# A change to a kernel

A Trainium2 kernel in raw Bass. Each change is traced through the code before it is run; then its result is given, and at the end why.

## The inputs

The reference program's inputs, by name, type and shape:

~~~text
x: float32 [4, 1024, 256]
ctx_1024: float32 [4, 64, 256]
L0_attn_W_qkv: float32 [256, 768]
L0_attn_b_qkv: float32 [768]
L0_attn_W_out: float32 [256, 256]
L0_attn_b_out: float32 [256]
L0_xattn_Wq: float32 [256, 256]
L0_xattn_bq: float32 [256]
L0_xattn_Wk: float32 [256, 256]
L0_xattn_bk: float32 [256]
L0_xattn_Wv: float32 [256, 256]
L0_xattn_bv: float32 [256]
L0_xattn_Wo: float32 [256, 256]
L0_xattn_bo: float32 [256]
L0_ffn_W_fc: float32 [1024, 256]
L0_ffn_ln_w: float32 [1024]
L0_ffn_ln_b: float32 [1024]
L0_ffn_W_proj: float32 [256, 1024]
~~~

## The kernel

This version passes the check below. Parts that the changes do not touch are left out, as marked.

~~~python
from contextlib import ExitStack
import concourse.bass as bass
from concourse import mybir
F32 = mybir.dt.float32
BF16 = mybir.dt.bfloat16
F32R = mybir.dt.float32r
ALU = mybir.AluOpType
ACT = mybir.ActivationFunctionType
AX = mybir.AxisListType
P = 128
B, S, E = 4, 1024, 256
H, D = 16, 16
CTX = 64
F = 1024
T = B * S
CH = 512
NCH = T // CH
BLK = CH // P
KT = E // P
HG = 4
NG = H // HG
GROUPS = B * NG
KB = S // P
QC = S // CH
MSLOTS = 66
UNITS = QC * KB
MAXT = UNITS * 4
SLOTS_Q = (0, 0, 1, 1, 0, 2)
SLOTS_K = (0, 1, 0, 1, 2, 0)
STACK = len(SLOTS_Q) * D
ROWS = STACK + 3
GROUP_LOADS = 16 * (2 * len(SLOTS_Q) + 1)
HT = F // P
# ... lines 34 to 46 stand in the diff
M_SLOTS = (41, 8)
def is_score(i):
    return any(s <= i < s + BLK for s in X_S)
def frees_before(i):
    return sum(1 for j in range(i % 4, i, 4) if not is_score(j))
X_USES = [frees_before(X_TILES + (r - X_TILES) % 4) for r in range(4)]
def free_count(c, i):
    return c * X_USES[i % 4] + frees_before(i) + X_BEFORE[i % 4]
def done_count(c, i):
    missing = sum(j <= i for j in X_OUT) if isinstance(c, int) and c == NCH - 1 else 0
    return X_TILES * c + i + 1 + len(X_OUT) - missing
def x1_count(c, k):
    r = X_OUT[k] % 4
    return c * X_USES[r] + X_BEFORE[r]
def build(nc, x, ctxT, wqkv, bqk, bv, wout, bout, wqT, bq2, wkT, bk2, wvT, bv2, woT, bo2,
          wfcT, lnw, lnb, wpT, ident_in, head_mask_in, half_mask_in, out):
    qk_scratch = nc.dram_tensor("qk_scratch", (3, 2 * E, T), BF16, kind="Internal").ap()
    v_scratch = nc.dram_tensor("v_scratch", (B, NG, P, KB, P), F32, kind="Internal").ap()
    m_scratch = nc.dram_tensor("m_scratch", (2 * GROUPS, 3, HG, CH), BF16, kind="Internal").ap()
    o_scratch = nc.dram_tensor("o_scratch", (NCH, E, CH), F32, kind="Internal").ap()
    s_scratch = nc.dram_tensor("s_scratch", (B, H, QC, CH), F32, kind="Internal").ap()
    r_scratch = nc.dram_tensor("r_scratch", (B, H, QC, CH), F32, kind="Internal").ap()
# ... lines 69 to 71 left out
    with ctx:
        def sb(name, shape, dt=F32, where=ctx):
            return where.enter_context(nc.sbuf_tensor(name, shape, dt))
        def sem(name):
            return ctx.enter_context(nc.semaphore(name))
        ps = ctx.enter_context(nc.psum_tensor("ps", [P, 8, 512], F32))
# ... lines 78 to 80 left out
        half_mask = sb("half_mask", [P, 2])
# ... lines 82 to 87 left out
        b_k2 = sb("b_k2", [P, 2])
        b_v2 = sb("b_v2", [P, E])
        b_o2 = sb("b_o2", [P, E])
        ln_w = sb("ln_w", [P, HT])
        ln_b = sb("ln_b", [P, HT])
        w_out = sb("w_out", [P, KT, E])
        w_q2 = sb("w_q2", [P, KT, E])
        w_o2 = sb("w_o2", [P, KT, E])
        t_fc = sb("t_fc", [P, KT, F])
        t_p = sb("t_p", [P, HT, E])
        b_f = sb("b_f", [P, E])
        s_c = sb("s_c", [P, B, SQ])
# ... lines 100 to 106 stand in the diff
        mv = sb("mv", [P, 2, BLK, 2])
        veps = sb("veps", [P, 2, BLK])
        rstd = sb("rstd", [P, 2, BLK])
        ab = ctx.enter_context(ExitStack())
        w_fc = sb("w_fc", [P, KT, F], F32, ab)
        w_p = sb("w_p", [P, HT, E], F32, ab)
        w_qkv = sb("w_qkv", [P, KT, 3 * E], F32, ab)
        w_k2 = sb("w_k2", [P, KT, E], F32, ab)
        w_v2 = sb("w_v2", [P, KT, E], F32, ab)
        ctx_dup = sb("ctx_dup", [P, KT, B, 2, CTX], F32, ab)
        v2b = sb("v2b", [P, E], F32, ab)
        xa = sb("xa", [P, BLK, E], F32, ab)
# ... lines 119 to 136 left out
        on_raw = sb("on_raw", [P, KT, CH])
        r_raw = sb("r_raw", [P, KT, CH])
        onT = sb("onT", [P, KT, CH])
        x_in = sb("x_in", [P, BLK, E])
        x_b = sb("x_b", [P, BLK, E])
        x1 = sb("x1", [P, BLK, E])
        x1_b = sb("x1_b", [P, BLK, E])
        x2 = sb("x2", [P, BLK, E])
        x2_f = sb("x2_f", [P, BLK, E])
        xn_1 = sb("xn_1", [P, BLK, E])
        xn_2 = sb("xn_2", [P, BLK, E])
        xn2T = sb("xn2T", [P, KT, CH])
# ... lines 149 to 161 stand in the diff
        fmv = sb("fmv", [P, 2, 2])
        fveps = sb("fveps", [P, 2])
        frstd = sb("frstd", [P, 2])
        xhat = sb("xhat", [P, BLK, F])
        fT = sb("fT", [P, 2, 2, CH])
        xo = sb("xo", [P, BLK, E])
        a_weights = sem("a_weights")
        c_weights = sem("c_weights")
        const_set = sem("const_set")
        ident_b_set = sem("ident_b_set")
        ones_set = sem("ones_set")
        abs_summed = sem("abs_summed")
# ... lines 174 to 191 left out
        prep_done = sem("prep_done")
# ... lines 193 to 204 left out
        o_copied = sem("o_copied")
        o_written = sem("o_written")
        on_loaded = sem("on_loaded")
        xc_loaded = sem("xc_loaded")
        s_loaded = sem("s_loaded")
        recip_done = sem("recip_done")
        r_written = sem("r_written")
        o_normed = sem("o_normed")
        xb_ready = sem("xb_ready")
        x1b_ready = sem("x1b_ready")
        kv_copied = sem("kv_copied")
# ... lines 216 to 222 stand in the diff
        fc_done = sem("fc_done")
        gelu_done = sem("gelu_done")
        fstats_done = sem("fstats_done")
        fmv_ready = sem("fmv_ready")
        fveps_done = sem("fveps_done")
        frstd_ready = sem("frstd_ready")
        xhat_done = sem("xhat_done")
        hT_done = sem("hT_done")
        xh_high = sem("xh_high")
        fh_ready = sem("fh_ready")
        ft_ready = sem("ft_ready")
# ... lines 234 to 238 left out
        def _(sp):
# ... lines 240 to 242 left out
            def phase_a(c, last):
# ... lines 244 to 254 left out
            with sp.Fori(1, NCH - 1) as c:
                phase_a(c, False)
            phase_a(NCH - 1, True)
            def load_group(b, g):
                for slots, base, dst in ((SLOTS_Q, 0, Qs[g]), (SLOTS_K, E, Ks[g])):
                    for i, part in enumerate(slots):
                        rows = qk_scratch[part, base + g * HG * D:base + (g + 1) * HG * D, bass.ts(b, S)]
                        sp.dma_start(dst[i * D:(i + 1) * D, :, :],
                                     rows.rearrange("(j d) t -> d j t", d=D)).then_inc(group_loaded[g], 16)
# ... lines 264 to 277 left out
            def o_write(G, b, g, qc):
                sp.wait_ge(o_copied, 2 * G + qc + 1)
                for j in range(HG):
                    rows = slice((g * HG + j) * D, (g * HG + j + 1) * D)
                    sp.dma_start(o_scratch[b * QC + qc, rows, :], ot[32 * j:32 * j + D, :]).then_inc(o_written, 16)
                sp.dma_start(s_scratch[b, g * HG:(g + 1) * HG, qc, :], ot[D:P:2 * D, :]).then_inc(o_written, 16)
            m_rows(0, 0, 0)
            def phase_b(b, last):
                for g in range(NG):
                    G = b * NG + g
                    if not last or g == 0:
                        sp.wait_ge(pv_done, UNITS * G)
                        load_group(b + (g + 3) // NG, (g + 3) % NG)
                    if last and g == 0:
                        sp.wait_ge(o_written, O_WRITES * 2 * NG * (B - 1))
                        for i in range(B - 1):
# ... lines 294 to 296 left out
                    if not (last and g == NG - 1):
# ... lines 298 to 300 left out
            with sp.Fori(1, B - 1) as b:
                phase_b(b, False)
            phase_b(B - 1, True)
            def load_o(b, qc):
                sp.dma_start(on_raw[:], o_scratch[b * QC + qc].rearrange("(k p) t -> p k t", p=P)).then_inc(on_loaded, 16)
                for k in range(KT):
                    sp.dma_start(r_raw[:, k, :], r_scratch[b, k * 8:(k + 1) * 8, qc, None, :].broadcast_to([8, D, CH])
# ... lines 308 to 311 left out
            for i in range(B - 1):
                r_write(i)
            sp.wait_ge(r_written, 16 * (B - 1))
            sp.wait_ge(prep_done, PREP_STEPS)
# ... lines 316 to 318 left out
            sp.dma_start(s_c[:, B - 1, :], sums(s_scratch, B - 1)).then_inc(s_loaded, 16)
# ... lines 320 to 322 left out
            def phase_c(c, b, qc, first=False, last=False):
                if not last:
                    sp.wait_ge(o_normed, c + 1)
                    load_o(b, qc)
                    sp.wait_ge(xb_ready, c + 1)
                    load_xc(c + 1)
                if not first:
                    write_out(c - 1)
            phase_c(0, 0, 1, first=True)
            sp.wait_ge(recip_done, 2)
            r_write(B - 1)
            sp.wait_ge(r_written, 16 * B)
            with sp.Fori(1, B) as b:
                phase_c(2 * b - 1, b, 0)
                phase_c(2 * b, b, 1)
            phase_c(NCH - 1, None, None, last=True)
# ... lines 339 to 341 left out
        def _(pool):
# ... lines 343 to 348 left out
            def make_rstd(n, par=0):
                pool.wait_ge(mv_ready, n + 1)
                pool.tensor_tensor(veps[:, par], mv[:, par, :, 1], eps[:], ALU.add).then_inc(veps_done, 1)
# ... lines 352 to 357 left out
            def phase_a(c, last=False):
                part3(c, 0)
                if not last:
                    make_rstd(c + 1)
                part3(c, 1)
                if not last:
# ... lines 364 to 376 left out
            with pool.Fori(1, NCH - 2) as c:
# ... lines 378 to 380 left out
            def f_rstd(c, blk):
                n = BLK * c + blk
                s = blk % 2
                pool.wait_ge(fmv_ready, n + 1)
                pool.tensor_tensor(fveps[:, s:s + 1], fmv[:, s, 1:2], eps[:, 0:1], ALU.add).then_inc(fveps_done, 1)
                pool.wait_ge(fveps_done, n + 1)
                pool.tensor_tensor(frstd[:, s:s + 1], fveps[:, s:s + 1], mhalf[:, 0:1], ALU.pow).then_inc(frstd_ready, 1)
            def x_plus_b(c):
                pool.wait_ge(xc_loaded, 16 * (c + 1))
                pool.tensor_tensor(x_b[:], x_in[:], b_out[:, None, :].broadcast_to([P, BLK, E]),
                                   ALU.add).then_inc(xb_ready, 1)
# ... lines 392 to 400 stand in the diff
                pool.tensor_tensor(x1_b[:], x1[:], b_o2[:, None, :].broadcast_to([P, BLK, E]),
                                   ALU.add).then_inc(x1b_ready, 1)
            def x2_plus_b(c):
                pool.wait_ge(out_added, 2 * c)
                for i in (X_O2, X_O2 + 1):
                    pool.wait_ge(x_free[i % 4], free_count(c, i) + 1)
                pool.tensor_tensor(x2_f[:], x2[:], b_f[:, None, :].broadcast_to([P, BLK, E]),
                                   ALU.add).then_inc(x2_kept, 1)
            pool.wait_ge(c_weights, C_LOADS)
# ... lines 410 to 436 stand in the diff
        def _(act):
            for h in range(2):
                for k in range(KT):
                    act.dma_start(ctx_dup[:, k, :, h, :],
                                  ctxT[k * P:(k + 1) * P, :].rearrange("p (b t) -> p b t", b=B)).then_inc(c_weights, 16)
            for t, d in ((w_out, wout), (w_q2, wqT), (w_k2, wkT), (w_v2, wvT), (w_o2, woT), (w_fc, wfcT), (w_p, wpT)):
                act.dma_start(t[:], d.rearrange("(k p) n -> p k n", p=P)).then_inc(c_weights, 16)
            for t, d in ((b_q2, bq2), (b_k2, bk2), (ln_w, lnw), (ln_b, lnb), (head_mask, head_mask_in),
                         (half_mask, half_mask_in), (b_out, bout.partition_broadcast(P)),
                         (b_v2, bv2.partition_broadcast(P)), (b_o2, bo2.partition_broadcast(P))):
                act.dma_start(t[:], d).then_inc(c_weights, 16)
            act.wait_ge(a_weights, 16 * 4)
            act.activation(ident_b[:], ident[:], ACT.Copy).then_inc(ident_b_set, 1)
            def xT_copy(c, par):
                for k in range(KT):
                    act.wait_ge(tr_done, 2 * c + k + 1)
                    act.activation(xnT_a[:, par, k, :], ps[:, k, :], ACT.Copy).then_inc(xT_copied, 1)
# ... lines 454 to 459 left out
            def part2(c, m):
                act.wait_ge(rest_done, 4 * c + m + 1)
                act.activation(parts[:, m, 1, :], rest[:, m % 2, :], ACT.Copy).then_inc(part2_done, 1)
            def phase_a(c, par, last=False):
# ... lines 464 to 468 left out
                if not last:
# ... lines 470 to 475 left out
            with act.Fori(1, NCH - 1, 2) as c:
# ... lines 477 to 486 left out
            def m_copy(f, qc):
                act.wait_ge(m_transposed, f + 1)
                act.wait_ge(m_written, 16 * f)
                act.activation(mt[:], ps[:, 5 + M_SLOTS[qc] % 3, :].bitcast(BF16)[0:48, 0:P], ACT.Copy).then_inc(m_copied, 1)
            def exps(U, par):
                for h in range(2):
                    act.wait_ge(st_done, 2 * U + h + 1)
                    act.activation(prob[:, par, h].rearrange("p a q -> p (a q)"),
                                   ps[:, 2 * h:2 * h + 2, :].rearrange("p a q -> p (a q)"),
                                   ACT.Exp).then_inc(exp_done, 1)
# ... lines 497 to 499 left out
            def phase_b(b, last):
                for g in range(NG):
                    G = b * NG + g
                    end = last and g == NG - 1
                    for s in range(UNITS):
                        U = G * UNITS + s
# ... lines 506 to 512 left out
                        if s % KB == KB - 1:
# ... lines 514 to 516 left out
                            act.activation(ot[:], ps[:, 4, :], ACT.Copy).then_inc(o_copied, 1)
            phase_b(0, False)
            with act.Fori(1, B - 1) as b:
                phase_b(b, False)
            phase_b(B - 1, True)
            def x_ready(c, i):
                act.wait_ge(x_done, done_count(c, i))
            def x_copy(c, i, dst, done=None):
                x_ready(c, i)
                act.activation(dst, ps[:, i % 4, :], ACT.Copy).then_inc(done or x_free[i % 4], 1)
            def gelu(c, blk):
                act.wait_ge(fc_done, BLK * c + blk + 1)
                act.wait_ge(xhat_done, BLK * c + max(blk - 1, 0))
                r = 4 + 2 * (blk % 2)
                act.activation(gl[:, blk % 2, :], ps[:, r:r + 2, :].rearrange("p a q -> p (a q)"),
                               ACT.Gelu).then_inc(gelu_done, 1)
            def ft_high(c, t):
                act.wait_ge(hT_done, HT * c + t + 1)
                act.activation(fT[:, t % 2, 0, :].bitcast(F32R), ps[:, 4 + t % 2, :], ACT.Identity,
# ... lines 536 to 543 stand in the diff
                ffn(gelu, 0)
                ffn(gelu, 1)
                ffn(gelu, 2)
                for k in range(KT):
                    x_copy(c, X_T2 + k, xn2T[:, k, :])
                ffn(gelu, 3)
                for m in range(KT):
                    x_ready(c, X_Q2 + m)
                    act.activation(q2T[:, m, :], ps[:, (X_Q2 + m) % 4, :], ACT.Identity,
                                   bias=b_q2[:, m:m + 1]).then_inc(x_free[(X_Q2 + m) % 4], 1)
                for m in range(KT):
                    for blk in range(BLK):
                        c_exp(c, m, blk)
                        if m == 1 and blk % 2 == 1:
                            ffn(ft_high, 2 + blk // 2)
                    if m == 0:
                        ffn(ft_high, 0)
                    for blk in range(BLK):
                        i = X_PT[m] + blk
                        x_ready(c, i)
# ... lines 564 to 582 stand in the diff
                ft_high(NCH - 1, t)
        @block.vector
        def _(dve):
            dve.memset(vx[:, :, :, D:32], float(E) ** 0.5).then_inc(ones_set, 1)
            def ln_stats(n, src, par=0):
                for blk in range(BLK):
                    i = dve.bn_stats(stats[:, par, blk, :], src[:, blk, :])
                i.then_inc(stats_done, 1)
                dve.wait_ge(stats_done, n + 1)
                dve.tensor_copy(touch[:], stats[:, par, 0, 0:1])
                for blk in range(BLK):
                    i = dve.bn_aggr(mv[:, par, blk, :], stats[:, par, blk, :])
                i.then_inc(mv_ready, 1)
            def ln_apply(n, src, dst, par=0):
                dve.wait_ge(rstd_ready, n + 1)
                for blk in range(BLK):
                    i = dve.tensor_scalar(dst[:, blk, :], src[:, blk, :], mv[:, par, blk, 0:1], rstd[:, par, blk:blk + 1],
                                          ALU.subtract, ALU.mult)
# ... lines 601 to 607 left out
            def v_copy(c):
                dve.wait_ge(v_written, 16 * NG * c)
                for i in range(2):
                    dve.wait_ge(v_mm_done, 2 * c + i + 1)
                    dve.tensor_tensor(vx[:, 2 * i:2 * i + 2, :, 0:D],
                                      ps[:, 2 + i, :].rearrange("p (b h d) -> p b h d", b=2, h=H),
                                      b_v[:].rearrange("p (b h d) -> p b h d", b=1, h=H).broadcast_to([P, 2, H, D]),
                                      ALU.add).then_inc(v_copied, 1)
            def rest1(c, m):
                dve.wait_ge(parts_ready, 4 * c + max(m - 1, 0))
                dve.wait_ge(part1_done, 4 * c + m + 1)
                dve.scalar_tensor_tensor(out=rest[:, m % 2, :], in0=ps[:, 4 + m, :], scalar=b_qk[:, m:m + 1],
                                         in1=parts[:, m, 0, :], op0=ALU.add, op1=ALU.subtract).then_inc(rest_done, 1)
            def phase_a(c, last):
                v_copy(c)
                rest1(c, 0)
                if not last:
                    a_stats(c + 1)
                rest1(c, 1)
                if not last:
# ... lines 628 to 635 left out
            with dve.Fori(1, NCH - 1) as c:
                phase_a(c, False)
            phase_a(NCH - 1, True)
            def reduce_tile(G, t):
                dve.wait_ge(max_mm_done, MAXT * G + t + 1)
                qc, i = divmod(t, MAXT // 2)
                dve.tensor_reduce(maxes[:, qc, i // 2, i % 2:i % 2 + 1], ps[:, 5 + max_slot(t) % 3, :], AX.X,
                                  ALU.max).then_inc(max_reduced, 1)
            def split_max(f, qc, step):
# ... lines 645 to 647 left out
                elif step == 1:
                    dve.wait_ge(m_step, 3 * f + 1)
                    dve.wait_ge(m_transposed, f)
                    dve.tensor_scalar(msp[:, 0, :], mrow[:], -1.0, None, ALU.mult).then_inc(m_step, 1)
                elif step == 2:
                    dve.wait_ge(m_step, 3 * f + 2)
                    dve.scalar_tensor_tensor(out=mrest[:], in0=mrow[:], scalar=-1.0, in1=msp[:, 0, :],
                                             op0=ALU.mult, op1=ALU.subtract).then_inc(m_step, 1)
# ... lines 656 to 670 left out
            def phase_b(b, last):
                for g in range(NG - 1 if last else NG):
                    max_pass(b * NG + g + 1)
            phase_b(0, False)
            with dve.Fori(1, B - 1) as b:
                phase_b(b, False)
            phase_b(B - 1, True)
            for step in range(5):
                split_max(2 * GROUPS - 1, 1, step)
            def reciprocals(n, lo, hi):
                dve.wait_ge(s_loaded, 16 * hi)
                dve.reciprocal(s_c[:, lo:hi, :], s_c[:, lo:hi, :]).then_inc(recip_done, 1)
            reciprocals(0, 0, B - 1)
            dve.wait_ge(c_weights, C_LOADS)
            n = 0
            dve.wait_ge(prep_mm, 1)
            for m in range(KT):
                src = ps[:, 5, m * B * CTX:(m + 1) * B * CTX].rearrange("p (b t) -> p b t", b=B)
                for h in range(8):
                    i = dve.tensor_scalar(kbd[:, :, (m * 8 + h) * CTX:(m * 8 + h + 1) * CTX], src, b_k2[:, m:m + 1], head_mask[:, h:h + 1],
# ... lines 691 to 698 stand in the diff
                                  ALU.add).then_inc(prep_done, 1)
                n += 1
                dve.wait_ge(prep_done, n)
                v2v = v2b[:].rearrange("p (r h d) -> p r h d", r=PAIRS, h=2)
                for h in range(2):
                    i = dve.tensor_scalar(vbd[:, b, :, h * D:(h + 1) * D], v2v[:, :, h, :], half_mask[:, h:h + 1], None, ALU.mult)
                i.then_inc(prep_done, 1)
                n += 1
                dve.wait_ge(prep_done, n)
            dve.wait_ge(prep_mm, 4)
            dve.tensor_scalar(thr[:, 0, :], ps[:, 5, 0:2], 1.0 / (E * F), ABS_EPS, ALU.mult, ALU.add).then_inc(prep_done, 1)
            n += 1
            dve.wait_ge(prep_done, n)
            dve.tensor_scalar(thr[:, 1, :], thr[:, 0, :], 0.5, None, ALU.mult)
            dve.tensor_scalar(thr[:, 2, :], thr[:, 0, :], -0.5, None, ALU.mult).then_inc(prep_done, 1)
            n += 1
            dve.wait_ge(prep_done, n)
            neg = vx[:].rearrange("p b h d -> p (b h d)")
            for i, (w, ternary) in enumerate(((w_fc, t_fc), (w_p, t_p))):
                wf = w[:].rearrange("p k n -> p (k n)")
                dve.tensor_scalar(neg, wf, thr[:, 2, i:i + 1], None, ALU.is_lt).then_inc(prep_done, 1)
                n += 1
                dve.wait_ge(prep_done, n)
                dve.scalar_tensor_tensor(out=ternary[:].rearrange("p k n -> p (k n)").bitcast(F32R), in0=wf,
                                         scalar=thr[:, 1, i:i + 1], in1=neg,
                                         op0=ALU.is_gt, op1=ALU.subtract).then_inc(prep_done, 1)
                n += 1
                dve.wait_ge(prep_done, n)
            dve.tensor_tensor(vx[:, 0:2].rearrange("p b h d -> p (b h d)").rearrange("p (t c) -> p t c", t=HT),
                              ln_b[:, :, None].broadcast_to([P, HT, P]),
                              ones[:, None, :].broadcast_to([P, HT, P]), ALU.mult).then_inc(prep_done, 1)
            n += 1
            dve.wait_ge(prep_mm, 5)
            dve.tensor_copy(b_f[:], ps[:, 6, 0:E]).then_inc(prep_done, 1)
            n += 1
            assert n == PREP_STEPS
            def x_ready(c, i):
                dve.wait_ge(x_done, done_count(c, i))
            def add_tile(c, i, dst, src, k):
# ... lines 738 to 763 stand in the diff
                dve.wait_ge(gelu_done, n + 1)
                for h in range(2):
                    i = dve.bn_stats(fstats[:, k, h, :], gl[:, k, h * 512:(h + 1) * 512])
                i.then_inc(fstats_done, 1)
                dve.wait_ge(fstats_done, n + 1)
                dve.tensor_copy(touch[:], fstats[:, k, 0, 0:1])
                dve.bn_aggr(fmv[:, k, :], fstats[:, k, :, :]).then_inc(fmv_ready, 1)
            def f_apply(c, blk):
                k = blk % 2
                dve.wait_ge(frstd_ready, BLK * c + blk + 1)
                dve.tensor_scalar(xhat[:, blk, :], gl[:, k, :], fmv[:, k, 0:1], frstd[:, k:k + 1],
                                  ALU.subtract, ALU.mult).then_inc(xhat_done, 1)
            def x1_half(c, k):
                r = X_OUT[k] % 4
                dve.wait_ge(x_done, (k + 1) if isinstance(c, int) and c == 0 else done_count(c - 1, X_OUT[k]))
                dve.tensor_tensor(x1[:, 2 * k:2 * k + 2, :], ps[:, r, :].rearrange("p (b e) -> p b e", b=2),
                                  x_b[:, 2 * k:2 * k + 2, :], ALU.add).then_inc(x_free[r], 1)
            def x1_stats(c):
                for k in range(2):
                    dve.wait_ge(x_free[X_OUT[k] % 4], x1_count(c, k))
                ln_stats(NCH + 2 * c, x1)
            def ft_low(c, t):
                dve.wait_ge(fh_ready, HT * c + t + 1)
                dve.scalar_tensor_tensor(out=fT[:, t % 2, 1, :].bitcast(F32R), in0=ps[:, 4 + t % 2, :],
                                         scalar=ln_w[:, t:t + 1], in1=fT[:, t % 2, 0, :],
                                         op0=ALU.mult, op1=ALU.subtract).then_inc(ft_ready, 1)
            def x3_low(c):
                for k in range(KT):
                    i = X_T3 + k
                    dve.wait_ge(xh_high, KT * c + k + 1)
                    dve.tensor_tensor(xn3T[:, 1, k, :].bitcast(F32R), ps[:, i % 4, :], xn3T[:, 0, k, :],
                                      ALU.subtract).then_inc(x_free[i % 4], 1)
            def f_out(c):
# ... lines 797 to 799 left out
                for i in range(2):
                    dve.tensor_tensor(xo[:, 2 * i:2 * i + 2, :], ps[:, 6 + i, :].rearrange("p (b e) -> p b e", b=2),
                                      x2_f[:, 2 * i:2 * i + 2, :], ALU.add).then_inc(out_added, 1)
            dve.wait_ge(xb_ready, 1)
            for k in range(2):
                x1_half(0, k)
            x1_stats(0)
            def phase_c(c, first, last):
                def ffn(f, *a):
                    if not first:
                        f(c - 1, *a)
                ffn(f_stats, 0)
                ln_apply(NCH + 2 * c, x1, xn_1)
                ffn(f_stats, 1)
# ... lines 814 to 837 stand in the diff
                    dve.wait_ge(x2_kept, c)
                for k in range(2):
                    add_tile(c, X_O2 + k, x2, x1_b, k)
                ffn(ft_low, 6)
                for i in (X_O2, X_O2 + 1):
                    dve.wait_ge(x_free[i % 4], free_count(c, i) + 1)
                ln_stats(NCH + 2 * c + 1, x2, 1)
                ffn(ft_low, 7)
                ffn(f_out)
                ln_apply(NCH + 2 * c + 1, x2, xn_2, 1)
                if not last:
# ... lines 849 to 851 left out
                if not last:
                    x1_half(c + 1, 1)
                    x1_stats(c + 1)
            phase_c(0, True, False)
            phase_c(1, False, False)
            with dve.Fori(2, NCH - 1) as c:
                phase_c(c, False, False)
            phase_c(NCH - 1, False, True)
# ... lines 860 to 862 left out
            for t in range(HT):
                ft_low(NCH - 1, t)
            f_out(NCH - 1)
        @block.tensor
        def _(pe):
# ... lines 868 to 891 left out
            def phase_a(c, par, last=False):
# ... lines 893 to 895 left out
                if not last:
# ... lines 897 to 903 left out
            with pe.Fori(1, NCH - 1, 2) as c:
# ... lines 905 to 907 left out
            def prepare(n):
                if n == 0:
# ... lines 910 to 912 left out
                    for m in range(KT):
                        for k in range(KT):
                            i = mm(ps[:, 5, m * B * CTX:(m + 1) * B * CTX].rearrange("p (b t) -> p b t", b=B),
# ... lines 916 to 921 left out
                elif n == 4:
                    pe.wait_ge(prep_done, PREP_STEPS - 1)
# ... lines 924 to 926 left out
                else:
                    pe.wait_ge(abs_summed, 2)
                    pe.wait_ge(prep_done, 1)
# ... lines 930 to 932 left out
            def slot_free(G, k, first):
                k -= 3
                if k in M_SLOTS:
                    f = 2 * G + (0 if k == M_SLOTS[0] else -1)
                    if not (first and k == M_SLOTS[1]):
# ... lines 938 to 941 left out
                elif not first:
                    pe.wait_ge(max_reduced, MAXT * G + k + 1)
            def max_tile(G, g, t, first=False):
# ... lines 945 to 947 left out
                slot_free(G, max_slot(t), first)
                pe.matmul(ps[:, 5 + max_slot(t) % 3, :], Qs[g][0:STACK, j, q0:q0 + P],
                          Ks[g][0:STACK, j, half * 512:(half + 1) * 512], start=True, stop=True).then_inc(max_mm_done, 1)
            def max_transpose(G, f, qc, last=False):
                k = M_SLOTS[qc]
                if last:
# ... lines 954 to 959 left out
            def scores(U, g, s, h, free=True):
                qc, kb = divmod(s, KB)
                if free:
                    pe.wait_ge(exp_done, 2 * U + h - 1)
                for j in (2 * h, 2 * h + 1):
                    i = pe.matmul(ps[:, j, :], Ks[g][0:ROWS, j, kb * P:(kb + 1) * P],
                                  Qs[g][0:ROWS, j, qc * CH:(qc + 1) * CH], start=True, stop=True)
                i.then_inc(st_done, 1)
# ... lines 968 to 983 left out
            scores(0, 0, 0, 0, False)
            scores(0, 0, 0, 1, False)
            def phase_b(b, last):
                for g in range(NG):
                    G = b * NG + g
                    end = last and g == NG - 1
                    g1 = (g + 1) % NG
                    for s in range(UNITS):
                        U = G * UNITS + s
# ... lines 993 to 1002 left out
                        for h in range(2):
                            if not end:
                                max_tile(G + 1, g1, 4 * s + h)
                            if not (end and s == UNITS - 1):
                                nxt = (g1, 0) if s == UNITS - 1 else (g, s + 1)
                                scores(U + 1, nxt[0], nxt[1], h)
# ... lines 1009 to 1016 left out
            with pe.Fori(1, B - 1) as b:
                phase_b(b, False)
            phase_b(B - 1, True)
# ... lines 1020 to 1023 left out
            def x_bank(c, i):
                before = i - 4
                if is_score(before):
                    m = 0 if before < X_S[1] else 1
                    pe.wait_ge(sc_ready, 8 * c + 4 * m + before - X_S[m] + 1)
                else:
                    pe.wait_ge(x_free[i % 4], free_count(c, i))
                return i % 4
            def pair_of_blocks(r, t, lhs, w):
# ... lines 1033 to 1036 left out
                n.then_inc(x_done, 1)
            def transposes(c, i, xn):
                for k in range(KT):
                    r = x_bank(c, i + k)
                    for blk in range(BLK):
                        n = pe.transpose(ps[:, r, blk * P:(blk + 1) * P], xn[:, blk, k * P:(k + 1) * P], ident[:])
                    n.then_inc(x_done, 1)
            def ready(c, i):
                pe.wait_ge(x_free[i % 4], free_count(c, i) + 1)
            def q2(c):
                for k in range(KT):
                    ready(c, X_T2 + k)
                for m in range(KT):
                    r = x_bank(c, X_Q2 + m)
# ... lines 1051 to 1068 stand in the diff
                        n = pe.transpose(ps[:, r, pr * P:(pr + 1) * P], pe_[:, blk, pr * P:(pr + 1) * P], ident[:])
                    n.then_inc(x_done, 1)
            def x_values(c):
# ... lines 1072 to 1082 stand in the diff
                    for i in (X_T3, X_T3 + 1):
                        ready(c, i)
                    pe.wait_ge(ft_ready, HT * c)
                elif blk == 1:
                    pe.wait_ge(out_added, 2 * c)
                else:
                    pe.wait_ge(gelu_done, BLK * c + blk - 1)
                for h in range(2):
                    for n, (part, k) in enumerate((part, k) for part in range(2) for k in range(KT)):
                        i = mm(ps[:, 4 + 2 * (blk % 2) + h, :], xn3T[:, part, k, blk * P:(blk + 1) * P].bitcast(F32R),
                               t_fc[:, k, h * 512:(h + 1) * 512].bitcast(F32R), n, 2 * KT)
# ... lines 1094 to 1108 left out
                                          fT[:, (t - 1) % 2, part, blk * P:(blk + 1) * P].bitcast(F32R),
                                          t_p[:, t - 1, :].bitcast(F32R),
                                          start=(t == 1 and blk % 2 == 0 and part == 0), stop=(t == HT and part == 1),
                                          skip_group_check=True)
                    if t == HT:
                        i.then_inc(acc_done, 1)
            def phase_c(c, first, last):
                def ffn(f, *a):
                    if not first:
                        f(c - 1, *a)
                ffn(fc, 0)
                ffn(fc, 1)
# ... lines 1121 to 1144 stand in the diff
                ffn(f_tile, 7)
                ffn(f_tile, 8)
                if not last:
                    pe.wait_ge(o_normed, c + 2)
                    pair_of_blocks(x_bank(c, X_OUT[0]), 0, onT, w_out)
                pe.wait_ge(xn_ready, NCH + 2 * c + 2)
                transposes(c, X_T3, xn_2)
                if not last:
                    pair_of_blocks(x_bank(c, X_OUT[1]), 1, onT, w_out)
            pe.wait_ge(o_normed, 1)
            for t in range(2):
                pair_of_blocks(X_OUT[t] % 4, t, onT, w_out)
            phase_c(0, True, False)
            phase_c(1, False, False)
            with pe.Fori(2, NCH - 1) as c:
                phase_c(c, False, False)
            phase_c(NCH - 1, False, True)
# ... lines 1162 to 1165 left out
def kernel(x, ctx_1024, L0_attn_W_qkv, L0_attn_b_qkv, L0_attn_W_out, L0_attn_b_out,
# ... lines 1167 to 1174 left out
    arrays = {
        "x": np.asarray(x).reshape(T, E),
        "ctxT": np.asarray(ctx_1024).reshape(B * CTX, E).T,
# ... lines 1178 to 1186 left out
        "head_mask": (rows // D == np.arange(8)[None]).astype(np.float32),
        "half_mask": (rows // CTX == np.arange(2)[None]).astype(np.float32),
# ... lines 1189 to 1195 left out
    return r.results[0]["out"].reshape(B, S, E)
~~~

## The check

Each version is built for the chip and then run in the instruction-level simulator with its race detector on. The run must end, and the outputs must be finite and agree with the reference within bounds. A version can fail by a data race, a semaphore race, a deadlock, NaN or inf, wrong values, a read of memory that it has not written, or a refusal by the build. The simulator fills memory that was never written with NaN and refuses most reads of bytes that still belong to an earlier tile. The race detector takes semaphore waits and drains, with what follows from them, as order. Queue order serves between TensorE's matmuls and transposes, except in the row-tile case below; on another engine it does not order a compute instruction's write after an earlier compute instruction's read, whatever the distance. It also counts as data races, when nothing orders them, two engines on one PSUM bank and 32-partition quadrant, reads included; two matmuls from different row tiles of one tiling mode into one bank and quadrant; and two Pool instructions in which different Q7 cores both read or both write the same 16 partitions, the cores being counted from each operand's start partition. A wait on an engine's compute instruction covers its earlier compute instructions. Most reads of SBUF or PSUM bytes last written under another tensor's name are refused, padding included.

## Change 1, to the kernel above

~~~diff
--- before.py
+++ after.py
@@ -34,13 +34,12 @@
 PAIRS = H // 2
 LN_EPS = 1e-5
 ABS_EPS = 1e-6
-X_T2, X_Q2, X_S, X_PT, X_PV, X_OT, X_O2, X_OUT, X_T3 = 0, 2, (4, 12), (8, 16), 20, 24, 26, (28, 31), 29
-X_TILES = 32
+X_T2, X_Q2, X_S, X_PT, X_PV, X_O2, X_OUT, X_T3 = 0, 2, (4, 12), (8, 16), 20, 22, (24, 27), 25
+X_TILES = 28
 X_BEFORE = [sum(i % 4 == r for i in X_OUT) for r in range(4)]
 C_LOADS = 16 * (2 * KT + 7 + 9)
-VW = 2 * D + 2
 O_WRITES = 16 * (HG + 1)
-PREP_STEPS = 2 + 2 * B + 2 + 4 + 2
+PREP_STEPS = 1 + 2 * B + 2 + 4 + 2
 SQ = QC * CH * H // P
 def max_slot(t):
     return t + (t >= 8) + (t >= 40)
@@ -100,7 +99,7 @@
         abs_sum = sb("abs_sum", [P, 2])
         thr = sb("thr", [P, 3, 2])
         kbd = sb("kbd", [P, B, KT * 8 * CTX])
-        vbd = sb("vbd", [P, B, PAIRS, VW])
+        vbd = sb("vbd", [P, B, PAIRS, 2 * D])
         touch = sb("touch", [P, 1])
         eps = sb("eps", [P, 4])
         stats = sb("stats", [P, 2, BLK, 6])
@@ -149,13 +148,13 @@
         xn3T = sb("xn3T", [P, 2, KT, CH])
         q2T = sb("q2T", [P, KT, CH])
         kcur = sb("kcur", [P, KT * 8 * CTX])
-        vcur = sb("vcur", [P, PAIRS, VW])
+        vcur = sb("vcur", [P, PAIRS, 2 * D])
         nmx = sb("nmx", [P, 2, 8])
         sc = sb("sc", [P, 2, CH])
         pe_ = sb("pe_", [P, BLK, CH])
         pT = sb("pT", [P, 2, 4, CH])
-        rs2 = sb("rs2", [P, BLK, PAIRS, 2])
-        on2 = sb("on2", [P, BLK, E])
+        psum = sb("psum", [P, 2, 8])
+        rsum = sb("rsum", [P, 2, 8])
         o2T = sb("o2T", [P, KT, CH])
         gl = sb("gl", [P, 2, F])
         fstats = sb("fstats", [P, 2, 2, 6])
@@ -216,7 +215,9 @@
         x2_kept = sem("x2_kept")
         x_done = sem("x_done")
         x_free = [sem(f"x_free{r}") for r in range(4)]
-        rs2_done = sem("rs2_done")
+        exp2_done = sem("exp2_done")
+        psum_done = sem("psum_done")
+        rsum_done = sem("rsum_done")
         nmx_done = sem("nmx_done")
         sc_ready = sem("sc_ready")
         p_ready = sem("p_ready")
@@ -392,9 +393,11 @@
             def normalise(c):
                 pool.wait_ge(on_loaded, 16 * (1 + KT) * (c + 1))
                 pool.tensor_tensor(onT[:], on_raw[:], r_raw[:], ALU.mult).then_inc(o_normed, 1)
-            def keys_and_values(c, b):
-                pool.tensor_copy(kcur[:], kbd[:, b]).then_inc(kv_copied, 1)
-                pool.tensor_copy(vcur[:], vbd[:, b]).then_inc(kv_copied, 1)
+            def probabilities(c, m, blk):
+                n = 8 * c + 4 * m + blk
+                pool.wait_ge(rsum_done, n + 1)
+                p = pe_[:, blk, :].rearrange("p (h t) -> p h t", h=8)
+                pool.tensor_tensor(p, p, rsum[:, blk % 2, :, None].broadcast_to([P, 8, CTX]), ALU.mult).then_inc(p_ready, 1)
             def x1_plus_b(c):
                 for k in range(2):
                     pool.wait_ge(x_free[X_OUT[k] % 4], x1_count(c, k))
@@ -410,27 +413,30 @@
             pool.wait_ge(prep_done, PREP_STEPS)
             normalise(0)
             x_plus_b(0)
-            keys_and_values(0, 0)
             make_rstd(NCH)
-            def phase_c(c, b, first=False, last=False):
+            def phase_c(c, first=False, last=False):
                 x1_plus_b(c)
-                if not first:
-                    for blk in range(BLK):
+                for blk in range(BLK):
+                    if not first:
                         f_rstd(c - 1, blk)
+                    if blk >= 2:
+                        probabilities(c, 0, blk - 2)
+                for blk in range(2, BLK):
+                    probabilities(c, 0, blk)
                 if not last:
                     x_plus_b(c + 1)
-                    pool.wait_ge(x_done, done_count(c, X_PV + BLK - 1))
+                for blk in range(BLK):
+                    probabilities(c, 1, blk)
+                if not last:
                     normalise(c + 1)
-                    keys_and_values(c + 1, b)
                 make_rstd(NCH + 2 * c + 1, 1)
                 x2_plus_b(c)
                 if not last:
                     make_rstd(NCH + 2 * c + 2)
-            phase_c(0, 0, first=True)
-            with pool.Fori(1, B) as b:
-                phase_c(2 * b - 1, b)
-                phase_c(2 * b, b)
-            phase_c(NCH - 1, None, last=True)
+            phase_c(0, first=True)
+            with pool.Fori(1, NCH - 1) as c:
+                phase_c(c)
+            phase_c(NCH - 1, last=True)
             for blk in range(BLK):
                 f_rstd(NCH - 1, blk)
         @block.scalar
@@ -536,8 +542,11 @@
                                scale=ln_w[:, t:t + 1]).then_inc(fh_ready, 1)
             def c_exp(c, m, blk):
                 act.wait_ge(sc_ready, 8 * c + 4 * m + blk + 1)
-                act.activation(pe_[:, blk, :], sc[:, blk % 2, :], ACT.Exp, scale=0.25).then_inc(p_ready, 1)
-            def phase_c(c, first, last):
+                act.activation(pe_[:, blk, :], sc[:, blk % 2, :], ACT.Exp, scale=0.25).then_inc(exp2_done, 1)
+            def keys_and_values(b):
+                act.activation(kcur[:], kbd[:, b], ACT.Copy).then_inc(kv_copied, 1)
+                act.activation(vcur[:], vbd[:, b], ACT.Copy).then_inc(kv_copied, 1)
+            def phase_c(c, b, first=False, last=False):
                 def ffn(f, *a):
                     if not first:
                         f(c - 1, *a)
@@ -564,19 +573,26 @@
                         act.activation(pT[:, m, :, blk * P:(blk + 1) * P],
                                        ps[:, i % 4, :].rearrange("p (r q) -> p r q", r=4),
                                        ACT.Copy).then_inc(x_free[i % 4], 1)
-                    ffn(ft_high, 1 if m == 0 else 4)
+                        if blk == 1:
+                            ffn(ft_high, 1 if m == 0 else 4)
+                for k in range(KT):
+                    x_copy(c, X_PV + k, o2T[:, k, :])
                 ffn(ft_high, 5)
-                for k in range(KT):
-                    x_copy(c, X_OT + k, o2T[:, k, :])
+                if not last:
+                    keys_and_values(b)
                 for t in range(6, HT):
                     ffn(ft_high, t)
                 for k in range(KT):
                     x_copy(c, X_T3 + k, xn3T[:, 0, k, :].bitcast(F32R), xh_high)
-            phase_c(0, True, False)
-            phase_c(1, False, False)
-            with act.Fori(2, NCH - 1) as c:
-                phase_c(c, False, False)
-            phase_c(NCH - 1, False, True)
+            act.wait_ge(prep_done, PREP_STEPS)
+            keys_and_values(0)
+            phase_c(0, 0, first=True)
+            phase_c(1, 1)
+            with act.Fori(1, B - 1) as b:
+                phase_c(2 * b, b)
+                phase_c(2 * b + 1, b + 1)
+            phase_c(NCH - 2, B - 1)
+            phase_c(NCH - 1, None, last=True)
             for blk in range(BLK):
                 gelu(NCH - 1, blk)
             for t in range(HT):
@@ -691,8 +707,6 @@
                                           ALU.add, ALU.mult)
             i.then_inc(prep_done, 1)
             n += 1
-            dve.tensor_copy(vbd[:, :, :, 2 * D:], half_mask[:, None, None, :].broadcast_to([P, B, PAIRS, 2])).then_inc(prep_done, 1)
-            n += 1
             for b in range(B):
                 dve.wait_ge(prep_mm, 2 + b // 2)
                 dve.tensor_tensor(v2b[:], ps[:, 6 + b // 2, (b % 2) * E:(b % 2 + 1) * E], b_v2[:],
@@ -738,26 +752,32 @@
                 x_ready(c, i)
                 dve.tensor_tensor(dst[:, 2 * k:2 * k + 2, :], ps[:, i % 4, :].rearrange("p (b e) -> p b e", b=2),
                                   src[:, 2 * k:2 * k + 2, :], ALU.add).then_inc(x_free[i % 4], 1)
+            def x_sums(c, m, blk):
+                n = 8 * c + 4 * m + blk
+                dve.wait_ge(exp2_done, n + 1)
+                dve.tensor_reduce(psum[:, blk % 2, :], pe_[:, blk, :].rearrange("p (h t) -> p h t", h=8), AX.X,
+                                  ALU.add).then_inc(psum_done, 1)
+            def x_recip(c, m, blk, first):
+                n = 8 * c + 4 * m + blk
+                if not first or 4 * m + blk >= 2:
+                    dve.wait_ge(p_ready, n - 1)
+                dve.wait_ge(psum_done, n + 1)
+                dve.reciprocal(rsum[:, blk % 2, :], psum[:, blk % 2, :]).then_inc(rsum_done, 1)
             def scores(c, m, blk, first):
                 i = X_S[m] + blk
                 s = ps[:, i % 4, :].rearrange("p (h t) -> p h t", h=8)
                 x_ready(c, i)
                 k = blk % 2
                 if not first or 4 * m + blk >= 2:
-                    dve.wait_ge(p_ready, 8 * c + 4 * m + blk - 1)
+                    dve.wait_ge(exp2_done, 8 * c + 4 * m + blk - 1)
                 dve.tensor_reduce(nmx[:, k, :], s, AX.X, ALU.max, negate=True).then_inc(nmx_done, 1)
+                if blk:
+                    x_sums(c, m, blk - 1)
                 dve.wait_ge(nmx_done, 8 * c + 4 * m + blk + 1)
                 dve.tensor_tensor(sc[:, k, :].rearrange("p (h t) -> p h t", h=8), s,
                                   nmx[:, k, :, None].broadcast_to([P, 8, CTX]), ALU.add).then_inc(sc_ready, 1)
-            def x_norm(c, blk):
-                i = X_PV + blk
-                x_ready(c, i)
-                pv = ps[:, i % 4, 0:PAIRS * VW].rearrange("p (r w) -> p r w", w=VW)
-                dve.reciprocal(rs2[:, blk], pv[:, :, 2 * D:]).then_inc(rs2_done, 1)
-                dve.wait_ge(rs2_done, BLK * c + blk + 1)
-                dve.tensor_tensor(on2[:, blk, :].rearrange("p (r h d) -> p r h d", r=PAIRS, h=2),
-                                  pv[:, :, 0:2 * D].rearrange("p r (h d) -> p r h d", h=2),
-                                  rs2[:, blk, :, :, None].broadcast_to([P, PAIRS, 2, D]), ALU.mult).then_inc(x_free[i % 4], 1)
+                if blk:
+                    x_recip(c, m, blk - 1, first)
             def f_stats(c, blk):
                 n = BLK * c + blk
                 k = blk % 2
@@ -814,24 +834,28 @@
                 ffn(f_apply, 0)
                 ffn(f_stats, 2)
                 ffn(f_apply, 1)
+                scores(c, 0, 0, first)
+                scores(c, 0, 1, first)
                 ffn(f_stats, 3)
                 ffn(f_apply, 2)
-                scores(c, 0, 0, first)
+                scores(c, 0, 2, first)
                 ffn(f_apply, 3)
-                for blk in range(1, BLK):
-                    scores(c, 0, blk, first)
-                ffn(ft_low, 0)
+                scores(c, 0, 3, first)
                 if first:
                     reciprocals(1, B - 1, B)
+                x_sums(c, 0, 3)
+                x_recip(c, 0, 3, first)
+                ffn(ft_low, 0)
+                ffn(ft_low, 1)
                 scores(c, 1, 0, first)
-                ffn(ft_low, 1)
-                for blk in range(1, BLK):
-                    scores(c, 1, blk, first)
-                    if blk >= 2:
-                        ffn(ft_low, blk)
+                scores(c, 1, 1, first)
+                ffn(ft_low, 2)
+                scores(c, 1, 2, first)
+                scores(c, 1, 3, first)
+                x_sums(c, 1, 3)
+                x_recip(c, 1, 3, first)
+                ffn(ft_low, 3)
                 ffn(ft_low, 4)
-                for blk in range(BLK):
-                    x_norm(c, blk)
                 ffn(ft_low, 5)
                 dve.wait_ge(x1b_ready, c + 1)
                 if not first:
@@ -1051,18 +1075,19 @@
                     for k in range(KT):
                         n = mm(ps[:, r, :], w_q2[:, k, m * P:(m + 1) * P], xn2T[:, k, :], k, KT)
                     n.then_inc(x_done, 1)
-            def x_scores(c, m):
-                if m == 0:
-                    pe.wait_ge(kv_copied, 2 * c + 2)
-                    ready(c, X_Q2)
-                else:
-                    ready(c, X_Q2 + 1)
-                for blk in range(BLK):
+            def x_scores(c, m, blocks):
+                if blocks[0] == 0:
+                    if m == 0:
+                        pe.wait_ge(kv_copied, 2 * c + 2)
+                        ready(c, X_Q2)
+                    else:
+                        ready(c, X_Q2 + 1)
+                for blk in blocks:
                     r = x_bank(c, X_S[m] + blk)
                     pe.matmul(ps[:, r, :], q2T[:, m, blk * P:(blk + 1) * P], kcur[:, m * 8 * CTX:(m + 1) * 8 * CTX],
                               start=True, stop=True).then_inc(x_done, 1)
-            def x_pT(c, m):
-                for blk in range(BLK):
+            def x_pT(c, m, blocks):
+                for blk in blocks:
                     r = x_bank(c, X_PT[m] + blk)
                     pe.wait_ge(p_ready, 8 * c + 4 * m + blk + 1)
                     for pr in range(4):
@@ -1072,11 +1097,10 @@
                 for m in range(KT):
                     for blk in range(BLK):
                         ready(c, X_PT[m] + blk)
-                for blk in range(BLK):
-                    r = x_bank(c, X_PV + blk)
-                    for pair in range(PAIRS):
-                        n = pe.matmul(ps[:, r, pair * VW:(pair + 1) * VW], pT[:, pair // 4, pair % 4, blk * P:(blk + 1) * P],
-                                      vcur[:, pair, :], start=True, stop=True)
+                    r = x_bank(c, X_PV + m)
+                    for pr in range(4):
+                        n = pe.matmul(ps[32 * pr:32 * pr + 32, r, :], vcur[:, 4 * m + pr, :], pT[:, m, pr, :],
+                                      start=True, stop=True)
                     n.then_inc(x_done, 1)
             def fc(c, blk):
                 if blk == 0:
@@ -1121,24 +1145,25 @@
                 ffn(fc, 2)
                 pe.wait_ge(xn_ready, NCH + 2 * c + 1)
                 transposes(c, X_T2, xn_1)
+                q2(c)
+                x_scores(c, 0, (0, 1))
                 ffn(fc, 3)
-                q2(c)
-                x_scores(c, 0)
+                x_scores(c, 0, (2, 3))
                 ffn(f_tile, 0)
-                x_pT(c, 0)
+                x_pT(c, 0, (0, 1))
                 ffn(f_tile, 1)
-                x_scores(c, 1)
+                x_pT(c, 0, (2, 3))
+                x_scores(c, 1, (0, 1))
                 ffn(f_tile, 2)
+                x_scores(c, 1, (2, 3))
                 ffn(f_tile, 3)
-                x_pT(c, 1)
+                x_pT(c, 1, (0, 1))
                 ffn(f_tile, 4)
+                x_pT(c, 1, (2, 3))
                 x_values(c)
                 ffn(f_tile, 5)
-                for blk in range(BLK):
-                    ready(c, X_PV + blk)
-                transposes(c, X_OT, on2)
                 for k in range(KT):
-                    ready(c, X_OT + k)
+                    ready(c, X_PV + k)
                 for t in range(2):
                     pair_of_blocks(x_bank(c, X_O2 + t), t, o2T, w_o2)
                 ffn(f_tile, 6)
~~~

### Trace

1. Hunks in order.
 - Constants: tile slots per chunk fall from 32 to 28. X_PV is 20, 21; X_O2 is 22, 23; X_OUT is (24, 27); X_T3 is 25, 26. VW goes and PREP_STEPS drops by one.
 - `vbd` and `vcur` narrow to 2*D columns.
 - `psum` and `rsum` [P,2,8] replace `rs2` and `on2`.
 - Semaphores: `exp2_done`, `psum_done`, `rsum_done` replace `rs2_done`.
 - Pool: `probabilities` multiplies `pe_` in place and increments p_ready; `keys_and_values` leaves; phase_c is reordered and one x_done wait is removed.
 - ACT: exps increment exp2_done; `keys_and_values` arrives; PV tiles are copied into o2T; the loop is repaired by batch.
 - DVE: mask-column copy removed; `x_sums` and `x_recip` added; `x_norm` removed; phase_c reordered.
 - PE: `x_scores` and `x_pT` take block lists; `x_values` writes four column tiles per bank; phase_c is reordered.

2. Slot counts. Bank 0 holds tiles 0, 4, 8, 12, 16, 20, 24, with 4 and 12 being scores, so there are 5 frees. Banks 1, 2 and 3 also have 5. X_BEFORE is [1,0,0,1]. Tile 0 of chunk c waits x_free[0] >= 5c+1, which x1_half(c,0) supplies. Tile 20 waits 5c+4, the copy of tile 16. Tile 8 follows score tile 4 and waits sc_ready 8c+1. PE issues 0..27 in order, and done_count for tile 25 of the last chunk gives 28c+27, which equals 2 + 28c + 24 + 1. The counts agree.

3. PREP_STEPS is 1+8+2+4+2 = 17. Increments: kbd 1, v2b and vbd 8, thr 2, ternary 4, ln_b product 1, b_f 1, in all 17. `prepare(4)` waits 16, the ln_b product. All 32 columns of vbd are written by h = 0 and 1.

4. Is the new `x_values` legal? Output ps[32*pr:32*pr+32, r, :] starts at 0, 32, 64, 96; the stationary operand is [128,32] and the moving operand [128,512], one bank. The Trainium skill's PSUM page clears written-bits per bank and written quadrant, so the four `start=True` matmuls do not disturb each other; they differ by column tile, not row tile. Row 32*pr + 16*h + d is head 8m+2pr+h, which is the layout o2T needs.

5. keys_and_values on ACT. Initial copy for chunk 0; phase 0 copies batch 0 for chunk 1; phase 1 copies batch 1 for chunk 2; b=1,2 serve chunks 3 to 6; phase 6 copies batch 3 for chunk 7. kv_copied reaches 2c+2. The overwrite follows `x_copy(c, X_PV + 1, ...)`, whose x_done covers all score and value matmuls of c.

6. normalise(c+1) lost its x_done wait. Is onT still being read? probabilities(c,1,3) waited rsum_done, which follows exp2_done, sc_ready and x_done of tile 15 in chunk c. PE issued that after tiles 24 and 27 of chunk c-1, the readers of onT. The order survives.

7. psum and rsum reuse. x_sums(n) overwrites psum[n%2], last read by the reciprocal n-2. The DVE has since waited nmx_done for a reduction issued after that reciprocal, which covers it. rsum is guarded by `dve.wait_ge(p_ready, n - 1)`. At c=0, n=2 that asks for 1, probability 0.

8. pe_ reuse. exp(c,1,blk) overwrites pe_[blk] with only a sc_ready wait, but ACT has already passed x_ready for tiles 8..11, and those transposes follow Pool's p_ready. Ordered.

9. Does the new interleaving have a cycle? Chunk 0 first: `ffn` does nothing. PE runs T2, q2 and scores (0,1); ACT copies T2 and then Q2, with no gelu between; DVE takes scores 0 and 1; Pool multiplies after each reciprocal. `x_recip(c,0,3)` waits p_ready 2, reached by probabilities 0 and 1. No cycle in chunk 0.

10. Chunk 1, where ffn is active with c-1 = 0. PE order now:
 - `ffn(fc, 0)`, `ffn(fc, 1)`, `ffn(fc, 2)`, T2 transposes
 - `q2(c)`
 - `x_scores(c, 0, (0, 1))`
 - `ffn(fc, 3)`
 
 In x_scores, blocks[0]==0 and m==0 give `pe.wait_ge(kv_copied, 2 * c + 2)`, then `ready(c, X_Q2)`. That waits x_free[2] >= free_count(1,2)+1 = 5+0+0+1 = 6.

11. Who supplies the sixth increment of x_free[2]? Chunk 0 gives five: tiles 2, 10, 18 by ACT and 22, 26 by DVE. The sixth is chunk 1's Q2 tile 2, incremented by ACT's `act.activation(q2T[:, m, :], ...)`.

12. Where does that sit on ACT? The order, untouched by the diff, is `ffn(gelu, 2)`, the T2 copies, `ffn(gelu, 3)`, and only then the loop over Q2. gelu(0,3) begins with `act.wait_ge(fc_done, BLK * c + blk + 1)`, that is fc_done >= 4.

13. Can fc_done be 4 there? The waits count one completion per block. PE has issued fc(0,0), fc(0,1) and fc(0,2), so the count is 3. The fourth comes from fc(0,3), which PE issues only after its wait for x_free[2] >= 6. The fc_done increment line is left out, but the count used by gelu for blocks 0 to 3 is 1 to 4, and the previous PE order placed fc(3) before q2.

14. Can anything break the ring? No other engine increments x_free[2] until tile 10 of chunk 1, which PE issues later; DVE's next increments there are for tiles 22 and 26. ACT is in order, so the Q2 activation cannot pass gelu(3). PE's wait holds everything behind it. PE waits on ACT, ACT waits on PE, whatever the timing.

15. Remaining places, briefly. Pool's f_rstd and probabilities would wait on DVE scores at chunk 1 as a consequence. The SBUF total shrinks, since on2 and rs2 leave. ACT's wait for prep_done comes after its phase B, with no ACT work printed between that prep could need.

16. Weighing. No race or unwritten read was found in chunk 0, and the new operands look legal. The certain fault is the cross wait in chunk 1: PE at `ready(c, X_Q2)` before `ffn(fc, 3)`, and ACT at `ffn(gelu, 3)` before the q2T activation. The forecast is a deadlock at the start of chunk 1 of the last phase.

Verdict before the run: it deadlocks (chance of passing: 2 in 100).

### Result

The version deadlocked.

~~~text
DeadlockException: Deadlock detected!
simulate(): machine quiescent with 6 timeline(s) still parked — deadlock:
  Core 0: PE waits for ACT, ACT waits for PE.
  The program has branches, so an instruction said to be still to come may never run.
  Core 0: PE is stuck at I-12684 (EventSemaphore, just before kernel.py:1087): x_free2 (Sem155) is 5 and must be >= 6. ACT I-3292 (Activation, kernel.py:561) would add 1, but comes 2 instructions after I-3289, where ACT is stuck; 20 more instructions would add to it.
  Core 0: ACT is stuck at I-3289 (EventSemaphore, just before kernel.py:537): fc_done (Sem163) is 3 and must be >= 4. PE I-12696 (Matmult, kernel.py:893) would add 1, but comes 10 instructions after I-12684, where PE is stuck; 12 more instructions would add to it.
  Core 0: DVE is stuck at I-6717 (EventSemaphore, just before kernel.py:773): x_done (Sem152) is 34 and must be >= 35. PE I-12685 (Matmult, kernel.py:1087) would add 1, but comes 1 instruction after I-12684, where PE is stuck; 77 more instructions would add to it.
  Core 0: PL is stuck at I-1230 (TensorTensor, kernel.py:400): rsum_done (Sem159) is 8 and must be >= 9. DVE I-6730 (Reciprocal, kernel.py:765) would add 1, but comes 8 instructions after I-6717, where DVE is stuck; 23 more instructions would add to it.
  Core 0: SP is stuck at I-13829 (FusedRegOps, just before kernel.py:323): out_added (Sem175) is 0 and must be >= 2. DVE I-6843 (TensorTensor, kernel.py:821) would add 1, but comes 76 instructions after I-6717, where DVE is stuck; 7 more instructions would add to it.
~~~

## Trying a fix

Steps 10 to 14 found it: PE holds at x_free2, 5 of 6, before `ffn(fc, 3)`; ACT holds at fc_done, 3 of 4, in `ffn(gelu, 3)` before the Q2 activation. Moving that gelu behind the Q2 loop matches ACT to the new PE order.

~~~diff
--- before.py
+++ after.py
@@ -556,9 +556,9 @@
                 for k in range(KT):
                     x_copy(c, X_T2 + k, xn2T[:, k, :])
-                ffn(gelu, 3)
                 for m in range(KT):
                     x_ready(c, X_Q2 + m)
                     act.activation(q2T[:, m, :], ps[:, (X_Q2 + m) % 4, :], ACT.Identity,
                                    bias=b_q2[:, m:m + 1]).then_inc(x_free[(X_Q2 + m) % 4], 1)
+                ffn(gelu, 3)
                 for m in range(KT):
                     for blk in range(BLK):
~~~

Q2 needs only the T2 copies and free banks, so PE reaches `fc(c - 1, 3)`. The moved gelu then waits for xhat_done from `f_apply(c, 1)`, which DVE issues before any score, so no new ring appears. Counts and space do not change. The main risk is a second fault in the new interleaving or in left-out lines, since nothing past the start of chunk 1 has run yet. Chance of passing: 82 in 100.

The patched version passed the check.

The whole check passes, so the ring is gone and the check found no second fault; a chip did not run it. The patch cures the fault and keeps PE's new order. Putting `ffn(fc, 3)` back ahead of `x_scores(c, 0, (0, 1))` would also do by the code, untested. The forecast's "`f_apply(c, 1)`" should be `f_apply(c - 1, 1)`: `ffn` passes c - 1.

## Why change 1 failed

The deciding rule is in the code: each wait sits ahead of the other engine's increment in program order, so no timing frees them. The same ACT order stands in the starting kernel, where `ffn(fc, 3)` ahead of `q2(c)` protected it. A chip would hang too: the Trainium skill's TensorE page makes ACT strict FIFO and lets PE pull only LDWEIGHTS ahead.

The trace in hindsight. The forecast of a deadlock was right, and by the real cause; steps 10 to 14 decided it. Step 13 leaned on the left-out `fc_done` increment, inferring one per block from the gelu counts; the message confirms that the next matmul to come adds 1. Step 9's claim that chunk 0 has no cycle is borne out, since the stop is in chunk 1, and step 15's guess that Pool stalls only as a consequence also holds. The first run could not test the order arguments of steps 6 to 8 on onT, psum and pe_ beyond the stop. The patched version leaves those lines alone and ran to the end with the race detector on, with nothing reported against them.

To carry over. When a software-pipelined stage is moved on one engine across a wait, list for that trip the other engine's program order between its own wait on that stage and the increment the moved wait needs. Do it for the first trip in which the pipelined stage is active, since the first chunk skips it.
